# A change to a kernel

A Trainium2 kernel in raw Bass. Each change is traced through the code before it is run; then its result is given, and at the end why.

## The inputs

The reference program's inputs, by name, type and shape:

~~~text
x: float32 [64, 256, 256]
adj: int32 [64, 256, 256]
L0_gnn_W: float32 [256, 256]
L0_gnn_a: float32 [512, 1]
L0_ffn_W_in: float32 [256, 1160]
L0_ffn_conv_w: float32 [640, 4]
L0_ffn_conv_b: float32 [640]
L0_ffn_dt_bias: float32 [8]
L0_ffn_A_log: float32 [8]
L0_ffn_D: float32 [8]
L0_ffn_norm_w: float32 [512]
L0_ffn_W_out: float32 [512, 256]
L0_ffn_W_lin: float32 [256, 256]
L0_ffn_b_lin: float32 [256]
L1_gnn_adj: float32 [1]
L1_gnn_weight: float32 [4, 256, 256]
L1_gnn_bias: float32 [256]
L1_ffn_gate_w: float32 [256, 8]
L1_ffn_gate_b: float32 [8]
L1_ffn_w1: float32 [8, 256, 1024]
L1_ffn_b1: float32 [8, 1024]
L1_ffn_w2: float32 [8, 1024, 256]
L1_ffn_b2: float32 [8, 256]
~~~

## The kernel

This version passes the check below. Parts that the changes do not touch are left out, as marked.

~~~python
from contextlib import ExitStack
import concourse.bass as bass
from concourse import mybir
ALU = mybir.AluOpType
ACT = mybir.ActivationFunctionType
F32 = mybir.dt.float32
BF16 = mybir.dt.bfloat16
I32 = mybir.dt.int32
AX = mybir.AxisListType
P = 128
EPS = 1e-5
NEG_BIG = -9000000000000000.0
NEG_MASK = -1e30
SLOPE = 0.2
def need(eng, sem, n):
    if isinstance(n, int) and n <= 0:
        return
    eng.wait_ge(sem, n)
class Chain:
    def __init__(self, sem, per):
        self.sem, self.per, self.n = sem, per, 0
    def start(self):
        self.n = 0
    def link(self, eng, ins, b, carrier=None):
        self.n += 1
        assert self.n <= self.per
        ins.then_inc(self.sem, 1)
        eng.wait_ge(self.sem, b * self.per + self.n)
        if carrier:
            carrier(eng)
    def end(self):
        assert self.n == self.per, self.n
def graph_mamba_moe(nc, io, out):
    x_d, adj_d, adjt_d = io["x"], io["adj"], io["adjT"]
    NB, N, D = x_d.shape
    T = N // P
    DK = D // P
    DIN = io["L0_ffn_W_out"].shape[0]
    H = io["L0_ffn_D"].shape[0]
    HD = DIN // H
    XB = DIN // P
    CONVC = io["L0_ffn_conv_w"].shape[0]
    TAPS = io["L0_ffn_conv_w"].shape[1]
    NS = (CONVC - DIN) // 2
    CB = CONVC // P
    R = io["L1_gnn_weight"].shape[0]
    E = io["L1_ffn_gate_w"].shape[1]
    FF = io["L1_ffn_w1"].shape[2]
    FB = FF // P
    NT = NB * N
    CAP = -(-5 * NT // (4 * E))
    SLOTS = E * CAP
    TG = 4
    GROUP = TG * P
    EG = CAP // GROUP
    SC = CAP // P
    ROW = D + 4
    assert T == 2 and DK == 2 and XB == 4 and CB == XB + 1 and H == 2 * XB and 2 * NS == P
    assert R == 4 and E == 8 and CAP % GROUP == 0 and EG * TG == SC and NB >= 4
    EXPO = (2, 5, 3, 4)
    TRI = N + P
    ctx = ExitStack()
    with ctx:
        ctx.enter_context(nc.allow_non_contiguous_dma(reason="a few small vectors, one value to a partition"))
        def sb(name, shape, dt=F32):
            return ctx.enter_context(nc.sbuf_tensor(name, shape, dt))
        def sem(name):
            return ctx.enter_context(nc.semaphore(name))
        bank = [ctx.enter_context(nc.psum_tensor(f"bank{i}", [P, 512], F32)) for i in range(8)]
        rows_d = nc.dram_tensor("token_rows", [NT, ROW], F32, kind="Internal").ap()
        ids_d = nc.dram_tensor("slot_ids", [SLOTS + NT, 1], I32, kind="Internal").ap()
        identf = sb("identf", [P, P])
        identb = sb("identb", [P, P], BF16)
        onesb = sb("onesb", [P, P], BF16)
        triub = sb("triub", [P, P], BF16)
        negmask = sb("negmask", [P, P], BF16)
        sel = sb("sel", [72, H, P], BF16)
        selneg = sb("selneg", [72, H, N], BF16)
        ones_row = sb("ones_row", [P, N])
        mhalf = sb("mhalf", [P, T])
        BEATS = 256
# ... lines 82 to 88 left out
        conv_b = sb("conv_b", [P, CB])
        dt_b = sb("dt_b", [H, 1])
        a_log = sb("a_log", [H, 1])
        a_neg = sb("a_neg", [H, 2])
        d_col = sb("d_col", [P, XB])
        norm_w = sb("norm_w", [P, XB])
        w_lin = sb("w_lin", [P, DK, D])
# ... lines 96 to 103 left out
        base = sb("base", [P, E])
        tokf = sb("tokf", [P, T])
        ids_init = sb("ids_init", [P, SLOTS // P], I32)
        def pair(name, dt=F32, n=D):
            return sb(name, [P, 2, n], dt)
        x = pair("x_sb")
# ... lines 110 to 125 left out
        bT, cT = sb("bT", [NS, N]), sb("cT", [NS, N])
        dt_abs, dt_exp, dt_ln = sb("dt_abs", [H, N]), sb("dt_exp", [H, N]), sb("dt_ln", [H, N])
        dt_pos, dt, dA, cs = sb("dt_pos", [H, N]), sb("dt", [H, N]), sb("dA", [H, N]), sb("cs", [H, N])
        cs3 = sb("cs3", [72, N], BF16)
        cs_r, cs_m = sb("cs_r", [H, N]), sb("cs_m", [H, N], BF16)
        xdt = pair("xdt", F32, DIN)
        g = sb("g", [P, TRI + T * H])
        dtT = g[:, TRI:TRI + T * H].rearrange("p (t h) -> p t h", t=T)
        decay = sb("decay", [P, H, TRI])
        junk = decay[:, :, :].rearrange("p h n -> p (h n)")[:, 0:2 * DK * D].rearrange(
            "p (i k d) -> p i k d", i=2, k=DK)
        y, y2 = sb("y", [P, XB, N]), sb("y2", [P, XB, N])
# ... lines 138 to 173 left out
        LO = H * TRI // GROUP
        def hid(f):
            return hid_lo[:, f, :] if f < LO else hid_hi[:, f - LO, :]
        marks = masks[:, :, :, :].rearrange("p t r n -> p (t r n)").bitcast(mybir.dt.uint8)
        isp, isn, isnan = (marks[:, i * TG * D:(i + 1) * TG * D].rearrange("p (j d) -> p j d", d=D) for i in range(3))
        cpos, cneg, czero = sb("cpos", [P, D]), sb("cneg", [P, D]), sb("czero", [P, D])
        loads, built, built_v, prep_pe, prep_v, prep_a = map(
            sem, ("loads", "built", "built_v", "prep_pe", "prep_v", "prep_a"))
        x_in, adj_in, adjt_in = map(sem, ("x_in", "adj_in", "adjt_in"))
        var_ready = [sem(f"var_ready{i}") for i in range(5)]
        rstd_ready = [sem(f"rstd_ready{i}") for i in range(5)]
        ch1, ch1b, ch2, ch3, chr_ = (Chain(sem(n_), k_) for n_, k_ in
                                     (("dve_gat", 5), ("dve_gat_norm", 2), ("dve_mamba", 5), ("dve_rel", 2),
                                      ("dve_route", 15)))
        noedge_ready, xn0_ready, xn0_turned, xn0T_ready, wh_made, wh_ready, s_made, z_ready = map(
            sem, ("noedge_ready", "xn0_ready", "xn0_turned", "xn0T_ready", "wh_made", "wh_ready", "s_made", "z_ready"))
# ... lines 190 to 192 left out
        x1b_ready, proj_made, tap_ready, conv_ready, dt_act, dt_ready, cs_ready, zs_ready, bc_ready, xs_ready = map(
            sem, ("x1b_ready", "proj_made", "tap_ready", "conv_ready", "dt_act", "dt_ready", "cs_ready", "zs_ready",
                  "bc_ready", "xs_ready"))
        g_made, g_ready, x_turned, xdt_ready, expo_made, decay_ready, m_ready, y_made = map(
            sem, ("g_made", "g_ready", "x_turned", "xdt_ready", "expo_made", "decay_ready",
                  "m_ready", "y_made"))
        yd_ready, yz_ready, y2_ready, y2h_ready, y2s_ready, out_made, x2_ready = map(
            sem, ("yd_ready", "yz_ready", "y2_ready", "y2h_ready", "y2s_ready", "out_made", "x2_ready"))
# ... lines 201 to 218 left out
        def by_tile(a):
            return a.rearrange("(t p) d -> p t d", p=P)
        def col(a):
            return a.rearrange("(h o) -> h o", o=1)
# ... lines 223 to 251 left out
        EDMA = 4 * 16
        sites = [0]
        def carry(eng):
            sites[0] += 1
            beat = beats[:, sites[0] % BEATS:sites[0] % BEATS + 1]
            if eng is pool_engine[0]:
                return nc.gpsimd.tensor_tensor(beat, mhalf[:, 0:1], mhalf[:, 0:1], ALU.mult)
            else:
                nc.vector.memset(beat, 0.0)
        pool_engine = [None]
        def rounds(eng, step):
            step(0, None, None)
            step(1, 0, None)
            with eng.Fori(2, NB) as k:
                step(k, k - 1, k - 2)
            step(None, NB - 1, NB - 2)
            step(None, None, NB - 1)
        def expert_groups(eng, body):
            with eng.Fori(0, E // 2 - 1) as r:
                for i in range(2):
                    for q in range(EG):
                        body(r, i, q, False)
            for i in range(2):
                for q in range(EG):
                    body(E // 2 - 1, i, q, i == 1 and q == EG - 1)
        def after(r, i, q):
            if q + 1 < EG:
                return r, i, q + 1
            return (r, 1, 0) if i == 0 else (r + 1, 0, 0)
        def count(r, i, q):
            return 2 * EG * r + EG * i + q
        def count_own(r, i, q):
            return EG * r + (EG * i + q) // 2, (EG * i + q) % 2
        block = ctx.enter_context(nc.Block())
        @block.sync
        def _(sp):
            for dst, src in small:
                sp.dma_start(dst[:] if not isinstance(dst, bass.AP) else dst, src).then_inc(loads, 16)
            def step(b1_, b2_, b3_):
                if b1_ is not None:
                    need(sp, noedge_ready, b1_)
                    sp.dma_start(adj[:], adj_v[b1_]).then_inc(adj_in, 16)
                if b3_ is not None:
                    need(sp, masks_ready, b3_)
                    sp.dma_start(adjt[:], adjt_v[b3_]).then_inc(adjt_in, 16)
                    sp.wait_ge(x3_ready, b3_ + 1)
                    sp.dma_start(x3_v[b3_], row[:, :, 0:D]).then_inc(x3_out, 16)
                    sp.wait_ge(row_ready, b3_ + 1)
                    sp.dma_start(rows_v[b3_], row[:]).then_inc(rows_out, 16)
            def expert_weights(r, i):
                sp.dma_start(w1[i][:], w1_v[2 * r + i]).then_inc(ew_in[i], 16)
                sp.dma_start(w2[i][:], w2_v[2 * r + i]).then_inc(ew_in[i], 16)
                sp.dma_start(b1[i][:], b1_v[2 * r + i]).then_inc(ew_in[i], 16)
                sp.dma_start(b2[i][:], io["L1_ffn_b2"][2 * r + i].partition_broadcast(P)).then_inc(ew_in[i], 16)
            step(0, None, None)
            step(1, 0, None)
            for i in range(2):
                expert_weights(0, i)
            with sp.Fori(2, NB) as k:
                step(k, k - 1, k - 2)
            step(None, NB - 1, NB - 2)
            step(None, None, NB - 1)
            sp.wait_ge(ids_out, 16 * T * NB)
            sp.wait_ge(x3_out, 16 * NB)
            sp.wait_ge(rows_out, 16 * NB)
            for i in range(2):
                sp.dma_start(ids[i][:], ids_v[i]).then_inc(eid_in[i], 16)
            with sp.Fori(1, E // 2) as r:
                for i in range(2):
                    sp.wait_ge(expert_done[i], r)
                    sp.dma_start(ids[i][:], ids_v[2 * r + i]).then_inc(eid_in[i], 16)
                    expert_weights(r, i)
        @block.gpsimd
        def _(pool):
# ... lines 326 to 331 left out
            gp.memset(cs3[:], 0.0)
            for a, v in ((cpos, 1e4), (cneg, -1e4), (czero, 0.0)):
                gp.memset(a[:], v)
            gp.memset(negmask[:], 0.0)
            gp.memset(sel[:], 0.0)
            gp.memset(selneg[:], 0.0)
            gp.memset(identb[:], 0.0)
            gp.memset(identf[:], 0.0).then_inc(built, 1)
            pool.wait_ge(built, 1)
            for a in (identf, identb):
                gp.affine_select(a[:], a[:], [[-1, P]], ALU.not_equal, 1.0, base=0, channel_multiplier=1)
            gp.affine_select(triub[:], onesb[:], [[1, P]], ALU.is_ge, 0.0, base=0, channel_multiplier=-1)
            gp.affine_select(negmask[:], negmask[:], [[1, P]], ALU.is_ge, NEG_MASK, base=0, channel_multiplier=-1)
            for i, part in enumerate((0, 32, 64)):
                if i:
                    pool.wait_ge(built, 1 + i)
                gp.affine_select(sel[:], sel[:], [[-1, H], [0, P]], ALU.not_equal, 1.0, base=-part,
                                 channel_multiplier=1)
                gp.affine_select(selneg[:], selneg[:], [[-1, H], [0, N]], ALU.not_equal, -1.0, base=-part,
                                 channel_multiplier=1).then_inc(built, 1)
            gp.iota(base[:], [[CAP, E]], base=0, channel_multiplier=0, allow_small_or_imprecise_dtypes=True)
            gp.iota(lim[:], [[0, T], [CAP, E]], base=CAP, channel_multiplier=0, allow_small_or_imprecise_dtypes=True)
            gp.iota(rev[:], [[0, T], [-1, E]], base=E, channel_multiplier=0, allow_small_or_imprecise_dtypes=True)
            gp.iota(tokf[:], [[P, T]], base=-N, channel_multiplier=1, allow_small_or_imprecise_dtypes=True)
            gp.iota(ids_init[:], [[1, SLOTS // P]], base=NT, channel_multiplier=SLOTS // P).then_inc(built, 1)
            pool.wait_ge(built, 5)
            pool.dma_start(ids_d[0:SLOTS, :].rearrange("(p f) o -> p (f o)", p=P), ids_init[:]).then_inc(ids_set, 16)
            pool.wait_ge(ids_set, 16)
            def rsqrt(i, b):
                pool.wait_ge(var_ready[i], b + 1)
                gp.tensor_tensor(rstd[i][:], ve[i][:], mhalf[:], ALU.pow).then_inc(rstd_ready[i], 1)
            def step(b1_, b2_, b3_):
                if b1_ is not None:
                    rsqrt(0, b1_)
                if b2_ is not None:
                    if isinstance(b2_, int) and b2_ == 0:
                        pool.wait_ge(loads, 16 * len(small))
                    pool.wait_ge(x1_ready, b2_ + 1)
                    need(pool, x2_ready, b2_)
                    for t in range(T):
                        last = gp.tensor_tensor(x1b[:, t, :], x1[:, t, :], b_lin[:], ALU.add)
                    last.then_inc(x1b_ready, 1)
                if b3_ is not None:
                    pool.wait_ge(x2_ready, b3_ + 1)
                    need(pool, x3_ready, b3_)
                    pool.wait_ge(adjt_in, 16 * (b3_ + 1))
                    need(pool, h_made, 4 * b3_)
                    if b1_ is not None:
                        pool.wait_ge(adj_in, 16 * (b1_ + 1))
                        need(pool, e_ready, b1_)
                    for t in range(T):
                        last = gp.tensor_tensor(x2b[:, t, :], x2[:, t, :], b_rel[:], ALU.add)
                    last.then_inc(x2b_ready, 1)
                    for r in range(R):
                        last = gp.tensor_scalar(masks[:, :, r, :], adjt[:], float(r + 1), None, ALU.is_equal)
                    last.then_inc(masks_ready, 1)
                if b1_ is not None:
                    if b3_ is None:
                        pool.wait_ge(adj_in, 16 * (b1_ + 1))
                        need(pool, e_ready, b1_)
                    gp.tensor_scalar(noedge[:], adj[:], 0.0, NEG_BIG, ALU.is_le, ALU.mult).then_inc(noedge_ready, 1)
                if b3_ is not None:
                    rsqrt(3, b3_)
                if b1_ is not None:
                    rsqrt(1, b1_)
                if b2_ is not None:
                    pool.wait_ge(y2_ready, 2 * b2_ + 2)
                    need(pool, out_made, b2_)
                    gp.tensor_tensor(y2h[:], y2[:, 0:2, :], y2[:, 2:4, :], ALU.add).then_inc(y2h_ready, 1)
                    pool.wait_ge(y2h_ready, b2_ + 1)
                    gp.tensor_tensor(y2s[:], y2h[:, 0, :], y2h[:, 1, :], ALU.add).then_inc(y2s_ready, 1)
                if b2_ is not None:
                    rsqrt(4, b2_)
                if b3_ is not None:
                    pool.wait_ge(slot_ready, b3_ + 1)
                    carry(pool)
                    for t in range(T):
                        gp.indirect_dma_start(
                            ids_d, bass.IndirectOffsetOnAxis(slot[:, t:t + 1], 0), tid[:, t:t + 1], None,
                        ).then_inc(ids_out, 16)
                if b2_ is not None:
                    rsqrt(2, b2_)
# ... lines 414 to 416 left out
            def gather(r, i, q):
                if q == 0:
                    pool.wait_ge(idc_ready, 2 * r + i + 1)
                carry(pool).then_inc(carried, 1)
                for j in range(TG):
                    c = q * TG + j
                    gp.indirect_dma_start(
                        xg[q][:, j, :], None, rows_d, bass.IndirectOffsetOnAxis(idc[i][:, c:c + 1], 0),
                    ).then_inc(gath[q], 16)
            def body(r, i, q, last):
                own, s = count_own(r, i, q)
                if not (isinstance(r, int) and count(r, i, q) >= E * EG - 2):
# ... lines 429 to 447 left out
        def _(act):
            def copy(dst, src):
                return nc.scalar.activation(dst, src, ACT.Copy)
            def tap(c, b):
                src = bank[2][:, 0:N] if c == XB else bank[3 + c // 2][:, (c % 2) * N:(c % 2 + 1) * N]
                return nc.scalar.activation(conv[:, c, :], src, ACT.Identity, bias=conv_b[:, c:c + 1],
                                            scale=conv_w[:, c, TAPS - 1:TAPS])
            act.wait_ge(loads, 16 * len(small))
            nc.scalar.activation(a_neg[:, 0:1], a_log[:], ACT.Exp).then_inc(prep_a, 1)
            def h_part(c, b):
                need(act, gy_made, b)
                act.wait_ge(h_made, 4 * b + c + 1)
                copy(hT[:, 0, 512 * c:512 * (c + 1)], bank[6 + c][:, :]).then_inc(hT_ready, 1)
            def step(b1_, b2_, b3_):
                if b1_ is not None:
                    act.dma_start(x[:], x_v[b1_]).then_inc(x_in, 16)
                if b2_ is not None:
                    act.wait_ge(proj_made, 5 * b2_ + 1)
                    need(act, dt_ready, b2_)
                    v = bank[2][0:H, N:2 * N]
                    nc.scalar.activation(dt_abs[:], v, ACT.Abs, bias=dt_b[:]).then_inc(dt_act, 1)
                    act.wait_ge(dt_act, 3 * b2_ + 1)
                    nc.scalar.activation(dt_exp[:], dt_abs[:], ACT.Exp, scale=-1.0).then_inc(dt_act, 1)
                    need(act, xs_ready, b2_)
                    tap(XB, b2_).then_inc(tap_ready, 1)
# ... lines 473 to 478 left out
                    act.wait_ge(dt_act, 3 * b2_ + 2)
                    nc.scalar.activation(dt_ln[:], dt_exp[:], ACT.Ln, bias=1.0).then_inc(dt_act, 1)
                if b3_ is not None:
                    act.wait_ge(xn2_ready, b3_ + 1)
                    need(act, h_made, 4 * b3_)
                    copy(xp[0][:], xn2[:]).then_inc(part_a, 1)
                if b1_ is not None:
                    act.wait_ge(xn0_turned, b1_ + 1)
                    need(act, s_made, b1_)
                    copy(xn0T[:], bank[0][:, :]).then_inc(xn0T_ready, 1)
                if b3_ is not None:
                    act.wait_ge(part_v, 2 * b3_ + 1)
                    copy(xp[1][:], xr[:]).then_inc(part_a, 1)
                if b2_ is not None:
                    act.wait_ge(proj_made, 5 * b2_ + 4)
                    need(act, yz_ready, 2 * b2_)
                    nc.scalar.activation(zs[:, 0:2, :], bank[5][:, :], ACT.Silu).then_inc(zs_ready, 1)
                    act.wait_ge(proj_made, 5 * b2_ + 5)
                    nc.scalar.activation(zs[:, 2:4, :], bank[2][:, :], ACT.Silu).then_inc(zs_ready, 1)
                    act.wait_ge(conv_ready, 15 * b2_ + 3)
                    need(act, g_made, b2_)
                    nc.scalar.activation(bT[:], conv[0:NS, XB, :], ACT.Silu)
                    nc.scalar.activation(cT[:], conv[NS:P, XB, :], ACT.Silu).then_inc(bc_ready, 1)
                if b3_ is not None:
                    h_part(0, b3_)
# ... lines 504 to 509 left out
                if b1_ is not None:
                    act.wait_ge(s_made, b1_ + 1)
                    copy(s1[:], bank[0][:, N:N + T]).then_inc(s1_ready, 1)
                    act.wait_ge(s1_ready, b1_ + 1)
                    need(act, e_ready, b1_)
# ... lines 515 to 517 left out
                    act.wait_ge(wh_made, b1_ + 1)
                    need(act, hp_made, b1_)
                    copy(wh[:], bank[1][:, :]).then_inc(wh_ready, 1)
                if b2_ is not None:
                    act.wait_ge(g_made, b2_ + 1)
                    need(act, m_ready, 4 * b2_)
                    copy(g[:], bank[5][:, 0:TRI + T * H]).then_inc(g_ready, 1)
                if b3_ is not None:
                    for c in range(2):
                        act.wait_ge(h_made, 4 * b3_ + c + 3)
                        copy(hT[:, 1, 512 * c:512 * (c + 1)], bank[6 + c][:, :]).then_inc(hT_ready, 1)
                if b1_ is not None:
                    act.wait_ge(e_ready, b1_ + 1)
# ... lines 531 to 535 left out
                for h in range(H):
                    if b2_ is not None:
                        act.wait_ge(expo_made, 8 * b2_ + h + 1)
                        if h == 0:
                            need(act, y_made, 2 * b2_)
                        nc.scalar.activation(decay[:, h, :], bank[EXPO[h % 4]][:, 0:TRI], ACT.Exp).then_inc(decay_ready, 1)
                    if h == 3 and b1_ is not None:
                        act.wait_ge(prob_turned, b1_ + 1)
                        need(act, hp_made, b1_)
                        copy(probT[:], bank[0][:, :]).then_inc(probT_ready, 1)
                if b3_ is not None:
                    act.wait_ge(xn3_turned, b3_ + 1)
                    copy(xn3T[:], bank[7][:, :]).then_inc(xn3T_ready, 1)
                if b1_ is not None:
                    act.wait_ge(xn1_turned, b1_ + 1)
                    if b2_ is not None:
                        act.wait_ge(proj_made, 5 * b2_ + 5)
                    copy(xn1T[:], bank[0][:, :]).then_inc(xn1T_ready, 1)
                if b2_ is not None:
                    need(act, y2s_ready, b2_)
# ... lines 556 to 559 left out
                if b3_ is not None:
                    act.wait_ge(lg_ready, b3_ + 1)
                    nc.scalar.activation(ge[:], lg2[:], ACT.Exp).then_inc(ge_ready, 1)
            rounds(act, step)
            def turn(r, i, q):
                for k in range(DK):
                    act.wait_ge(xg_turned, 2 * count(r, i, q) + k + 1)
                    ins = copy(xgT[:, k, :], bank[6 + k][:, :])
                ins.then_inc(xgT_ready, 1)
            def body(r, i, q, last):
                n = count(r, i, q)
                if q == 0:
                    act.wait_ge(ew_in[i], EDMA * (r + 1))
                for f in range(FB):
                    act.wait_ge(up_made, FB * n + f + 1)
                    if f == 0 and not (isinstance(r, int) and n == 0):
                        act.wait_ge(down_made, 2 * n)
                    nc.scalar.activation(hid(f), bank[f % 4][:, :], ACT.Relu, bias=b1[i][:, f:f + 1]).then_inc(hid_ready, 1)
                if not last:
                    turn(*after(r, i, q))
# ... lines 580 to 582 left out
        def _(dve):
            v = nc.vector
            dve.wait_ge(loads, 16 * len(small))
            dve.wait_ge(built, 5)
            for i in range(2):
                for k in range(DK):
                    ins = v.tensor_tensor_reduce(junk[:, i, k, :], w_gat[:, k, :], a_bc[:, i, :], 1.0, 0.0, ALU.mult,
                                                 ALU.add, wa[:, i, k:k + 1])
            ins.then_inc(built_v, 1)
            for c in range(XB):
                ins = v.tensor_scalar(w_out[:, c, :], w_out[:, c, :], norm_w[:, c:c + 1], None, ALU.mult)
            ins.then_inc(prep_v, 1)
            dve.wait_ge(built_v, 1)
            for k in range(DK):
                v.tensor_scalar(wa2[:, k, :], ones_row[:, 0:P], wa[:, 1, k:k + 1], None, ALU.mult)
            dve.wait_ge(prep_a, 1)
            v.tensor_scalar(a_neg[:, 1:2], a_neg[:, 0:1], -1.0, None, ALU.mult).then_inc(prep_v, 1)
            dve.wait_ge(prep_pe, 1)
            for k in range(DK):
                ins = v.tensor_copy(w_outT[:, k, :], bank[k][:, :])
            ins.then_inc(prep_v, 1)
            dve.wait_ge(prep_pe, 2)
            for k in range(2):
                ins = v.tensor_copy(w_proj[:, 2 * k:2 * k + 2, :], bank[2 + k][:, :])
            ins.then_inc(prep_v, 1)
            dve.wait_ge(prep_v, 4)
            def deviation(i, src, chain, b):
                for t in range(T):
                    ins = v.bn_stats(stats[i][:, t, :], src[:, t, :])
                chain.link(dve, ins, b, carry)
                for t in range(T):
                    ins = v.bn_aggr(mv[i][:, t, :], stats[i][:, t, :])
                chain.link(dve, ins, b)
                v.tensor_scalar(ve[i][:], mv[i][:, :, 1], EPS, None, ALU.add).then_inc(var_ready[i], 1)
            def normalise(i, dst, src, done, b):
                dve.wait_ge(rstd_ready[i], b + 1)
                for t in range(T):
                    ins = v.tensor_scalar(dst[:, t, :], src[:, t, :], mv[i][:, t, 0:1], rstd[i][:, t:t + 1],
                                          ALU.subtract, ALU.mult)
                ins.then_inc(done, 1)
            def taps(c, b):
                src = bank[2][:, 0:N] if c == XB else bank[3 + c // 2][:, (c % 2) * N:(c % 2 + 1) * N]
                first = {XB: 0, 0: 3, 1: 6, 2: 9, 3: 12}[c]
                for k in range(1, TAPS):
                    v.scalar_tensor_tensor(conv[:, c, k:N], src[:, 0:N - k], conv_w[:, c, TAPS - 1 - k:TAPS - k],
                                           conv[:, c, k:N], ALU.mult, ALU.add).then_inc(conv_ready, 1)
                    dve.wait_ge(conv_ready, 15 * b + first + k)
            def weigh(pairs, b):
                for j in pairs:
                    dve.wait_ge(decay_ready, 8 * b + 2 * j + 2)
                    v.tensor_tensor(decay[:, 2 * j:2 * j + 2, :], decay[:, 2 * j:2 * j + 2, :],
                                    g[:, 0:TRI].unsqueeze(1).broadcast_to([P, 2, TRI]), ALU.mult).then_inc(m_ready, 1)
            def remainder(b):
                dve.wait_ge(part_a, 2 * b + 1)
                v.tensor_tensor(xr[:], xn2[:], xp[0][:], ALU.subtract).then_inc(part_v, 1)
            def step(b1_, b2_, b3_):
# ... lines 639 to 654 left out
                if b2_ is not None:
# ... lines 656 to 666 left out
                    ins = v.tensor_tensor(dt[:], dt_pos[:], dt_ln[:], ALU.add)
                    ins.then_inc(dt_ready, 1)
                    dve.wait_ge(dt_ready, b2_ + 1)
                    ch2.link(dve, v.tensor_scalar(dA[:], dt[:], a_neg[:, 1:2], None, ALU.mult), b2_)
                    ch2.link(dve, v.tensor_tensor_scan(cs[:], ones_row[0:H, :], dA[:], 0.0, ALU.mult, ALU.add), b2_)
                    need(dve, expo_made, 8 * b2_)
                    ch2.link(dve, v.tensor_copy(cs3[0:H, :], cs[:]), b2_)
                    ch2.link(dve, v.tensor_tensor(cs_r[:], cs[:], cs3[0:H, :], ALU.subtract), b2_)
                    v.tensor_copy(cs3[32:32 + H, :], cs_r[:])
                    ch2.link(dve, v.tensor_copy(cs_m[:], cs_r[:]), b2_)
                    v.tensor_tensor(cs3[64:64 + H, :], cs_r[:], cs_m[:], ALU.subtract).then_inc(cs_ready, 1)
                elif b3_ is not None:
                    dve.wait_ge(part_a, 2 * b3_ + 2)
                    v.tensor_tensor(xp[2][:], xr[:], xp[1][:], ALU.subtract).then_inc(part_v, 1)
                if b1_ is not None:
# ... lines 682 to 690 left out
                    ch1.link(dve, ins, b1_)
                    v.tensor_scalar(nmax[:], emax[:], -1.0, None, ALU.mult).then_inc(e_ready, 1)
                if b2_ is not None:
                    dve.wait_ge(g_ready, b2_ + 1)
                    need(dve, y_made, 2 * b2_)
                    for t in range(T):
                        dve.wait_ge(x_turned, 2 * b2_ + t + 1)
                        ins = v.tensor_tensor(xdt[:, t, :].rearrange("p (h c) -> p h c", h=H),
                                              bank[3 + t][:, :].rearrange("p (h c) -> p h c", h=H),
                                              dtT[:, t, :].unsqueeze(2).broadcast_to([P, H, HD]), ALU.mult)
                        ins.then_inc(xdt_ready, 1)
                    weigh(range(0, 2), b2_)
                if b3_ is not None:
# ... lines 704 to 732 left out
                if b2_ is not None:
                    for u in range(2):
                        dve.wait_ge(y_made, 2 * b2_ + 1 + u)
                        if u == 0:
                            need(dve, out_made, b2_)
# ... lines 738 to 797 left out
            def normalise_group(r, i, q):
                own, s = count_own(r, i, q)
                if q == 0:
                    dve.wait_ge(eid_in[i], 16 * (r + 1))
                dve.wait_ge(gath[q], 16 * TG * (2 * r + i + 1))
                if not (isinstance(r, int) and count(r, i, q) == 0):
                    dve.wait_ge(xg_turned, 2 * count(r, i, q))
                for j in range(TG):
                    ins = v.tensor_scalar(xgn[:, j, :], xg[q][:, j, 0:D], xg[q][:, j, D:D + 1], xg[q][:, j, D + 1:D + 2],
                                          ALU.subtract, ALU.mult)
                ins.then_inc(xgn_ready, 1)
            def clamp_ids(r, i):
                dve.wait_ge(eid_in[i], 16 * (r + 1))
                v.tensor_scalar(idc[i][:], ids[i][:], float(NT - 1), None, ALU.min).then_inc(idc_ready, 1)
            def body(r, i, q, last):
                n = count(r, i, q)
                own, s = count_own(r, i, q)
# ... lines 815 to 836 left out
                for mask, value in ((isp, cpos), (isn, cneg), (isnan, czero)):
                    che.link(dve, v.copy_predicated(yo[s][:], mask, value[:].unsqueeze(1).broadcast_to([P, TG, D])),
                             n, carry)
                v.tensor_tensor(yo[s][:], yo[s][:], xg[q][:, :, 0:D], ALU.add).then_inc(yo_ready, 1)
            def last_round(r):
                return isinstance(r, int) and r == E // 2 - 1
# ... lines 843 to 845 left out
        @block.tensor
        def _(pe):
            mm, turn = nc.tensor.matmul, nc.tensor.transpose
            pe.wait_ge(built, 5)
            pe.wait_ge(prep_v, 1)
            for k in range(DK):
                for c in range(XB):
                    ins = turn(bank[k][:, c * P:(c + 1) * P], w_out[:, c, k * P:(k + 1) * P], identf[:])
            ins.then_inc(prep_pe, 1)
            pe.wait_ge(prep_v, 3)
            for c in range(XB):
                for k in range(DK):
                    ins = mm(bank[2 + c // 2][:, (c % 2) * D:(c % 2 + 1) * D], w_outT[:, k, c * P:(c + 1) * P],
                             w_lin[:, k, :], start=k == 0, stop=k == DK - 1)
            ins.then_inc(prep_pe, 1)
            pe.wait_ge(prep_v, 4)
            def turn_pair(dst, src):
                for k in range(DK):
                    for t in range(T):
                        ins = turn(dst[:, k * N + t * P:k * N + (t + 1) * P], src[:, t, k * P:(k + 1) * P], identf[:])
                return ins
            def project(dst, first, width=P):
                for k in range(DK):
                    ins = mm(dst, w_in[:, k, first:first + width], xn1T[:, k, :], start=k == 0, stop=k == DK - 1)
                return ins
            def expo(heads, b):
                pe.wait_ge(cs_ready, b + 1)
                for h in heads:
                    if h == 0:
                        pe.wait_ge(zs_ready, 2 * b + 2)
                    elif h == 1:
                        pe.wait_ge(g_ready, b + 1)
                    elif h in (2, 3):
                        pe.wait_ge(xdt_ready, 2 * b + h - 1)
                    else:
                        pe.wait_ge(decay_ready, 8 * b + h - 3)
                    o = bank[EXPO[h % 4]]
                    for first, width, s, l in ((0, N, 0, 0), (N, TRI - N, P, P)):
                        mm(o[:, first:first + width], sel[:, h, :], cs3[:, l:N], start=True, stop=False)
                        mm(o[:, first:first + P], identb[:], negmask[:], start=False, stop=False,
                           skip_group_check=True)
                        ins = mm(o[:, first:first + width], cs3[:, s:s + P], selneg[:, h, 0:width], start=False,
                                 stop=True)
                    ins.then_inc(expo_made, 1)
            def step(b1_, b2_, b3_):
                if b2_ is not None:
                    pe.wait_ge(xn1T_ready, b2_ + 1)
# ... lines 893 to 941 left out
                                             stop=t == T - 1 and part == 2)
                            ins.then_inc(h_made, 1)
                if b2_ is not None:
                    pe.wait_ge(dt_ready, b2_ + 1)
                    pe.wait_ge(zs_ready, 2 * b2_ + 1)
                    pe.wait_ge(bc_ready, b2_ + 1)
                    mm(bank[5][:, 0:N], bT[:, 0:P], cT[:], start=True, stop=True)
                    mm(bank[5][:, N:TRI], bT[:, P:N], cT[:, P:N], start=True, stop=True)
                    for t in range(T):
                        ins = turn(bank[5][:, TRI + t * H:TRI + (t + 1) * H], dt[:, t * P:(t + 1) * P],
                                   identf[0:H, 0:H])
                    ins.then_inc(g_made, 1)
                    pe.wait_ge(xs_ready, b2_ + 1)
                    for t in range(T):
                        for c in range(XB):
                            ins = turn(bank[3 + t][:, c * P:(c + 1) * P], xs[:, c, t * P:(t + 1) * P], identf[:])
                        ins.then_inc(x_turned, 1)
                if b2_ is not None:
                    expo(range(0, 4), b2_)
                if b3_ is not None:
                    pe.wait_ge(hT_ready, 4 * b3_ + 4)
# ... lines 963 to 985 left out
                if b2_ is not None:
                    pe.wait_ge(decay_ready, 8 * b2_ + 8)
                    for j in range(XB):
                        pe.wait_ge(m_ready, 4 * b2_ + j + 1)
                        for t, first, past in ((0, 0, N), (1, N, TRI)):
                            for i in range(2):
# ... lines 992 to 995 left out
                        if j % 2:
                            ins.then_inc(y_made, 1)
                if b3_ is not None:
                    pe.wait_ge(xn3_ready, b3_ + 1)
# ... lines 1000 to 1032 left out
            def turn_group(r, i, q):
                n = count(r, i, q)
                pe.wait_ge(xgn_ready, n + 1)
                if not (isinstance(r, int) and n == 0):
                    pe.wait_ge(xgT_ready, n)
                for k in range(DK):
                    for j in range(TG):
                        ins = turn(bank[6 + k][:, j * P:(j + 1) * P], xgn[:, j, k * P:(k + 1) * P], identf[:])
                    ins.then_inc(xg_turned, 1)
# ... lines 1042 to 1066 left out
INPUTS = ['x', 'adj', 'L0_gnn_W', 'L0_gnn_a', 'L0_ffn_W_in', 'L0_ffn_conv_w', 'L0_ffn_conv_b', 'L0_ffn_dt_bias',
# ... lines 1068 to 1070 left out
def kernel(**inputs):
# ... lines 1072 to 1078 left out
    for name, a in given.items():
        arrays[f"in_{name}"] = a
        io[name] = nc.dram_tensor(f"in_{name}", a.shape, mybir.dt.from_np(a.dtype), kind="ExternalInput").ap()
# ... lines 1082 to 1085 left out
    out = nc.dram_tensor("out", (tokens + slots, d), F32, kind="ExternalOutput").ap()
# ... lines 1087 to 1090 left out
~~~

## The check

Each version is built for the chip and then run in the instruction-level simulator with its race detector on. The run must end, and the outputs must be finite and agree with the reference within bounds. A version can fail by a data race, a semaphore race, a deadlock, NaN or inf, wrong values, a read of memory that it has not written, or a refusal by the build. The simulator fills memory that was never written with NaN and refuses most reads of bytes that still belong to an earlier tile. The race detector takes semaphore waits and drains, with what follows from them, as order. Queue order serves between TensorE's matmuls and transposes, except in the row-tile case below; on another engine it does not order a compute instruction's write after an earlier compute instruction's read, whatever the distance. It also counts as data races, when nothing orders them, two engines on one PSUM bank and 32-partition quadrant, reads included; two matmuls from different row tiles of one tiling mode into one bank and quadrant; and two Pool instructions in which different Q7 cores both read or both write the same 16 partitions, the cores being counted from each operand's start partition. A wait on an engine's compute instruction covers its earlier compute instructions. Most reads of SBUF or PSUM bytes last written under another tensor's name are refused, padding included.

## Change 1, to the kernel above

~~~diff
--- before.py
+++ after.py
@@ -10,7 +10,8 @@
 P = 128
 EPS = 1e-5
 NEG_BIG = -9000000000000000.0
-NEG_MASK = -1e30
+BIG = 1e30
+STEP = 3
 SLOPE = 0.2
 def need(eng, sem, n):
     if isinstance(n, int) and n <= 0:
@@ -70,12 +71,9 @@
         rows_d = nc.dram_tensor("token_rows", [NT, ROW], F32, kind="Internal").ap()
         ids_d = nc.dram_tensor("slot_ids", [SLOTS + NT, 1], I32, kind="Internal").ap()
         identf = sb("identf", [P, P])
-        identb = sb("identb", [P, P], BF16)
         onesb = sb("onesb", [P, P], BF16)
         triub = sb("triub", [P, P], BF16)
-        negmask = sb("negmask", [P, P], BF16)
-        sel = sb("sel", [72, H, P], BF16)
-        selneg = sb("selneg", [72, H, N], BF16)
+        sel = sb("sel", [P, T, H, P], BF16)
         ones_row = sb("ones_row", [P, N])
         mhalf = sb("mhalf", [P, T])
         BEATS = 256
@@ -89,7 +87,7 @@
         conv_b = sb("conv_b", [P, CB])
         dt_b = sb("dt_b", [H, 1])
         a_log = sb("a_log", [H, 1])
-        a_neg = sb("a_neg", [H, 2])
+        a_exp = sb("a_exp", [H, 1])
         d_col = sb("d_col", [P, XB])
         norm_w = sb("norm_w", [P, XB])
         w_lin = sb("w_lin", [P, DK, D])
@@ -126,11 +124,14 @@
         bT, cT = sb("bT", [NS, N]), sb("cT", [NS, N])
         dt_abs, dt_exp, dt_ln = sb("dt_abs", [H, N]), sb("dt_exp", [H, N]), sb("dt_ln", [H, N])
         dt_pos, dt, dA, cs = sb("dt_pos", [H, N]), sb("dt", [H, N]), sb("dA", [H, N]), sb("cs", [H, N])
-        cs3 = sb("cs3", [72, N], BF16)
+        cs3 = sb("cs3", [P, N], BF16)
         cs_r, cs_m = sb("cs_r", [H, N]), sb("cs_m", [H, N], BF16)
         xdt = pair("xdt", F32, DIN)
-        g = sb("g", [P, TRI + T * H])
+        GW = TRI + 2 * T * H
+        g = sb("g", [P, GW])
+        gmask = sb("gmask", [P, GW])
         dtT = g[:, TRI:TRI + T * H].rearrange("p (t h) -> p t h", t=T)
+        csT = g[:, TRI + T * H:GW].rearrange("p (t h) -> p t h", t=T)
         decay = sb("decay", [P, H, TRI])
         junk = decay[:, :, :].rearrange("p h n -> p (h n)")[:, 0:2 * DK * D].rearrange(
             "p (i k d) -> p i k d", i=2, k=DK)
@@ -177,13 +178,13 @@
         marks = masks[:, :, :, :].rearrange("p t r n -> p (t r n)").bitcast(mybir.dt.uint8)
         isp, isn, isnan = (marks[:, i * TG * D:(i + 1) * TG * D].rearrange("p (j d) -> p j d", d=D) for i in range(3))
         cpos, cneg, czero = sb("cpos", [P, D]), sb("cneg", [P, D]), sb("czero", [P, D])
-        loads, built, built_v, prep_pe, prep_v, prep_a = map(
-            sem, ("loads", "built", "built_v", "prep_pe", "prep_v", "prep_a"))
+        loads, built, strip_done, built_v, prep_pe, prep_v, prep_a = map(
+            sem, ("loads", "built", "strip_done", "built_v", "prep_pe", "prep_v", "prep_a"))
         x_in, adj_in, adjt_in = map(sem, ("x_in", "adj_in", "adjt_in"))
         var_ready = [sem(f"var_ready{i}") for i in range(5)]
         rstd_ready = [sem(f"rstd_ready{i}") for i in range(5)]
         ch1, ch1b, ch2, ch3, chr_ = (Chain(sem(n_), k_) for n_, k_ in
-                                     (("dve_gat", 5), ("dve_gat_norm", 2), ("dve_mamba", 5), ("dve_rel", 2),
+                                     (("dve_gat", 5), ("dve_gat_norm", 2), ("dve_mamba", 4), ("dve_rel", 2),
                                       ("dve_route", 15)))
         noedge_ready, xn0_ready, xn0_turned, xn0T_ready, wh_made, wh_ready, s_made, z_ready = map(
             sem, ("noedge_ready", "xn0_ready", "xn0_turned", "xn0T_ready", "wh_made", "wh_ready", "s_made", "z_ready"))
@@ -193,8 +194,8 @@
         x1b_ready, proj_made, tap_ready, conv_ready, dt_act, dt_ready, cs_ready, zs_ready, bc_ready, xs_ready = map(
             sem, ("x1b_ready", "proj_made", "tap_ready", "conv_ready", "dt_act", "dt_ready", "cs_ready", "zs_ready",
                   "bc_ready", "xs_ready"))
-        g_made, g_ready, x_turned, xdt_ready, expo_made, decay_ready, m_ready, y_made = map(
-            sem, ("g_made", "g_ready", "x_turned", "xdt_ready", "expo_made", "decay_ready",
+        sum_made, g_made, g_ready, x_turned, xdt_ready, expo_made, decay_ready, m_ready, y_made = map(
+            sem, ("sum_made", "g_made", "g_ready", "x_turned", "xdt_ready", "expo_made", "decay_ready",
                   "m_ready", "y_made"))
         yd_ready, yz_ready, y2_ready, y2h_ready, y2s_ready, out_made, x2_ready = map(
             sem, ("yd_ready", "yz_ready", "y2_ready", "y2h_ready", "y2s_ready", "out_made", "x2_ready"))
@@ -332,29 +333,46 @@
             gp.memset(cs3[:], 0.0)
             for a, v in ((cpos, 1e4), (cneg, -1e4), (czero, 0.0)):
                 gp.memset(a[:], v)
-            gp.memset(negmask[:], 0.0)
+            gp.memset(gmask[:], 1.0)
             gp.memset(sel[:], 0.0)
-            gp.memset(selneg[:], 0.0)
-            gp.memset(identb[:], 0.0)
             gp.memset(identf[:], 0.0).then_inc(built, 1)
             pool.wait_ge(built, 1)
-            for a in (identf, identb):
-                gp.affine_select(a[:], a[:], [[-1, P]], ALU.not_equal, 1.0, base=0, channel_multiplier=1)
+            gp.affine_select(identf[:], identf[:], [[-1, P]], ALU.not_equal, 1.0, base=0, channel_multiplier=1)
             gp.affine_select(triub[:], onesb[:], [[1, P]], ALU.is_ge, 0.0, base=0, channel_multiplier=-1)
-            gp.affine_select(negmask[:], negmask[:], [[1, P]], ALU.is_ge, NEG_MASK, base=0, channel_multiplier=-1)
-            for i, part in enumerate((0, 32, 64)):
-                if i:
-                    pool.wait_ge(built, 1 + i)
-                gp.affine_select(sel[:], sel[:], [[-1, H], [0, P]], ALU.not_equal, 1.0, base=-part,
-                                 channel_multiplier=1)
-                gp.affine_select(selneg[:], selneg[:], [[-1, H], [0, N]], ALU.not_equal, -1.0, base=-part,
-                                 channel_multiplier=1).then_inc(built, 1)
+            for first in (0, N):
+                last = gp.affine_select(gmask[:, first:first + P], gmask[:, first:first + P], [[1, P]], ALU.is_ge, 0.0,
+                                        base=0, channel_multiplier=-1)
+            last.then_inc(built, 1)
+            pool.wait_ge(built, 2)
+            done = 0
+            for t, lo, hi, skip, first in ((1, 0, 32, 8, 0), (1, 32, 64, 8, 24), (0, 64, P, 8, 0)):
+                part = sel[lo:hi, t, :, :]
+                edge = cs3[lo:hi, t * P:(t + 1) * P]
+                gp.memset(part, 1.0)
+                gp.affine_select(edge, edge, [[1, P]], ALU.is_ge, BIG, base=STEP * (skip - first),
+                                 channel_multiplier=-STEP).then_inc(strip_done, 1)
+                pool.wait_ge(strip_done, done + 1)
+                gp.affine_select(part, part, [[0, H], [1, P]], ALU.is_ge, 0.0, base=STEP * (skip - first),
+                                 channel_multiplier=-STEP).then_inc(strip_done, 1)
+                pool.wait_ge(strip_done, done + 2)
+                gp.affine_select(part, part, [[0, H], [-1, P]], ALU.is_ge, 0.0, base=STEP * (first - skip) + STEP - 1,
+                                 channel_multiplier=STEP).then_inc(strip_done, 1)
+                pool.wait_ge(strip_done, done + 3)
+                gp.affine_select(part, part, [[0, H], [0, P]], ALU.is_ge, 0.0, base=-skip,
+                                 channel_multiplier=1).then_inc(strip_done, 1)
+                done += 4
+                pool.wait_ge(strip_done, done)
+            for part in (0, 32, 64):
+                gp.affine_select(sel[:], sel[:], [[0, T], [-1, H], [0, P]], ALU.not_equal, 1.0, base=-part,
+                                 channel_multiplier=1).then_inc(strip_done, 1)
+                done += 1
+                pool.wait_ge(strip_done, done)
             gp.iota(base[:], [[CAP, E]], base=0, channel_multiplier=0, allow_small_or_imprecise_dtypes=True)
             gp.iota(lim[:], [[0, T], [CAP, E]], base=CAP, channel_multiplier=0, allow_small_or_imprecise_dtypes=True)
             gp.iota(rev[:], [[0, T], [-1, E]], base=E, channel_multiplier=0, allow_small_or_imprecise_dtypes=True)
             gp.iota(tokf[:], [[P, T]], base=-N, channel_multiplier=1, allow_small_or_imprecise_dtypes=True)
             gp.iota(ids_init[:], [[1, SLOTS // P]], base=NT, channel_multiplier=SLOTS // P).then_inc(built, 1)
-            pool.wait_ge(built, 5)
+            pool.wait_ge(built, 3)
             pool.dma_start(ids_d[0:SLOTS, :].rearrange("(p f) o -> p (f o)", p=P), ids_init[:]).then_inc(ids_set, 16)
             pool.wait_ge(ids_set, 16)
             def rsqrt(i, b):
@@ -453,7 +471,7 @@
                 return nc.scalar.activation(conv[:, c, :], src, ACT.Identity, bias=conv_b[:, c:c + 1],
                                             scale=conv_w[:, c, TAPS - 1:TAPS])
             act.wait_ge(loads, 16 * len(small))
-            nc.scalar.activation(a_neg[:, 0:1], a_log[:], ACT.Exp).then_inc(prep_a, 1)
+            nc.scalar.activation(a_exp[:], a_log[:], ACT.Exp).then_inc(prep_a, 1)
             def h_part(c, b):
                 need(act, gy_made, b)
                 act.wait_ge(h_made, 4 * b + c + 1)
@@ -518,10 +536,6 @@
                     act.wait_ge(wh_made, b1_ + 1)
                     need(act, hp_made, b1_)
                     copy(wh[:], bank[1][:, :]).then_inc(wh_ready, 1)
-                if b2_ is not None:
-                    act.wait_ge(g_made, b2_ + 1)
-                    need(act, m_ready, 4 * b2_)
-                    copy(g[:], bank[5][:, 0:TRI + T * H]).then_inc(g_ready, 1)
                 if b3_ is not None:
                     for c in range(2):
                         act.wait_ge(h_made, 4 * b3_ + c + 3)
@@ -538,7 +552,11 @@
                         act.wait_ge(expo_made, 8 * b2_ + h + 1)
                         if h == 0:
                             need(act, y_made, 2 * b2_)
-                        nc.scalar.activation(decay[:, h, :], bank[EXPO[h % 4]][:, 0:TRI], ACT.Exp).then_inc(decay_ready, 1)
+                            act.wait_ge(g_ready, b2_ + 1)
+                        o = bank[EXPO[h % 4]]
+                        nc.scalar.activation(decay[:, h, 0:N], o[:, 0:N], ACT.Exp, bias=csT[:, 0, h:h + 1], scale=-1.0)
+                        nc.scalar.activation(decay[:, h, N:TRI], o[:, N:TRI], ACT.Exp, bias=csT[:, 1, h:h + 1],
+                                             scale=-1.0).then_inc(decay_ready, 1)
                     if h == 3 and b1_ is not None:
                         act.wait_ge(prob_turned, b1_ + 1)
                         need(act, hp_made, b1_)
@@ -583,7 +601,7 @@
         def _(dve):
             v = nc.vector
             dve.wait_ge(loads, 16 * len(small))
-            dve.wait_ge(built, 5)
+            dve.wait_ge(built, 3)
             for i in range(2):
                 for k in range(DK):
                     ins = v.tensor_tensor_reduce(junk[:, i, k, :], w_gat[:, k, :], a_bc[:, i, :], 1.0, 0.0, ALU.mult,
@@ -596,7 +614,6 @@
             for k in range(DK):
                 v.tensor_scalar(wa2[:, k, :], ones_row[:, 0:P], wa[:, 1, k:k + 1], None, ALU.mult)
             dve.wait_ge(prep_a, 1)
-            v.tensor_scalar(a_neg[:, 1:2], a_neg[:, 0:1], -1.0, None, ALU.mult).then_inc(prep_v, 1)
             dve.wait_ge(prep_pe, 1)
             for k in range(DK):
                 ins = v.tensor_copy(w_outT[:, k, :], bank[k][:, :])
@@ -605,7 +622,7 @@
             for k in range(2):
                 ins = v.tensor_copy(w_proj[:, 2 * k:2 * k + 2, :], bank[2 + k][:, :])
             ins.then_inc(prep_v, 1)
-            dve.wait_ge(prep_v, 4)
+            dve.wait_ge(prep_v, 3)
             def deviation(i, src, chain, b):
                 for t in range(T):
                     ins = v.bn_stats(stats[i][:, t, :], src[:, t, :])
@@ -630,8 +647,9 @@
             def weigh(pairs, b):
                 for j in pairs:
                     dve.wait_ge(decay_ready, 8 * b + 2 * j + 2)
-                    v.tensor_tensor(decay[:, 2 * j:2 * j + 2, :], decay[:, 2 * j:2 * j + 2, :],
-                                    g[:, 0:TRI].unsqueeze(1).broadcast_to([P, 2, TRI]), ALU.mult).then_inc(m_ready, 1)
+                    v.scalar_tensor_tensor(decay[:, 2 * j:2 * j + 2, :], decay[:, 2 * j:2 * j + 2, :], 1.0,
+                                           g[:, 0:TRI].unsqueeze(1).broadcast_to([P, 2, TRI]), ALU.min,
+                                           ALU.mult).then_inc(m_ready, 1)
             def remainder(b):
                 dve.wait_ge(part_a, 2 * b + 1)
                 v.tensor_tensor(xr[:], xn2[:], xp[0][:], ALU.subtract).then_inc(part_v, 1)
@@ -667,8 +685,9 @@
                     ins = v.tensor_tensor(dt[:], dt_pos[:], dt_ln[:], ALU.add)
                     ins.then_inc(dt_ready, 1)
                     dve.wait_ge(dt_ready, b2_ + 1)
-                    ch2.link(dve, v.tensor_scalar(dA[:], dt[:], a_neg[:, 1:2], None, ALU.mult), b2_)
-                    ch2.link(dve, v.tensor_tensor_scan(cs[:], ones_row[0:H, :], dA[:], 0.0, ALU.mult, ALU.add), b2_)
+                    ch2.link(dve, v.tensor_scalar(dA[:], dt[:], a_exp[:], None, ALU.mult), b2_)
+                    v.tensor_tensor_scan(cs[:], ones_row[0:H, :], dA[:], 0.0, ALU.mult, ALU.add).then_inc(sum_made, 1)
+                    dve.wait_ge(sum_made, b2_ + 1)
                     need(dve, expo_made, 8 * b2_)
                     ch2.link(dve, v.tensor_copy(cs3[0:H, :], cs[:]), b2_)
                     ch2.link(dve, v.tensor_tensor(cs_r[:], cs[:], cs3[0:H, :], ALU.subtract), b2_)
@@ -691,6 +710,8 @@
                     ch1.link(dve, ins, b1_)
                     v.tensor_scalar(nmax[:], emax[:], -1.0, None, ALU.mult).then_inc(e_ready, 1)
                 if b2_ is not None:
+                    dve.wait_ge(g_made, b2_ + 1)
+                    v.tensor_tensor(g[:], bank[5][:, 0:GW], gmask[:], ALU.mult).then_inc(g_ready, 1)
                     dve.wait_ge(g_ready, b2_ + 1)
                     need(dve, y_made, 2 * b2_)
                     for t in range(T):
@@ -846,19 +867,19 @@
         @block.tensor
         def _(pe):
             mm, turn = nc.tensor.matmul, nc.tensor.transpose
-            pe.wait_ge(built, 5)
+            pe.wait_ge(built, 3)
             pe.wait_ge(prep_v, 1)
             for k in range(DK):
                 for c in range(XB):
                     ins = turn(bank[k][:, c * P:(c + 1) * P], w_out[:, c, k * P:(k + 1) * P], identf[:])
             ins.then_inc(prep_pe, 1)
-            pe.wait_ge(prep_v, 3)
+            pe.wait_ge(prep_v, 2)
             for c in range(XB):
                 for k in range(DK):
                     ins = mm(bank[2 + c // 2][:, (c % 2) * D:(c % 2 + 1) * D], w_outT[:, k, c * P:(c + 1) * P],
                              w_lin[:, k, :], start=k == 0, stop=k == DK - 1)
             ins.then_inc(prep_pe, 1)
-            pe.wait_ge(prep_v, 4)
+            pe.wait_ge(prep_v, 3)
             def turn_pair(dst, src):
                 for k in range(DK):
                     for t in range(T):
@@ -880,13 +901,8 @@
                     else:
                         pe.wait_ge(decay_ready, 8 * b + h - 3)
                     o = bank[EXPO[h % 4]]
-                    for first, width, s, l in ((0, N, 0, 0), (N, TRI - N, P, P)):
-                        mm(o[:, first:first + width], sel[:, h, :], cs3[:, l:N], start=True, stop=False)
-                        mm(o[:, first:first + P], identb[:], negmask[:], start=False, stop=False,
-                           skip_group_check=True)
-                        ins = mm(o[:, first:first + width], cs3[:, s:s + P], selneg[:, h, 0:width], start=False,
-                                 stop=True)
-                    ins.then_inc(expo_made, 1)
+                    mm(o[:, 0:N], sel[:, 0, h, :], cs3[:], start=True, stop=True)
+                    mm(o[:, N:TRI], sel[:, 1, h, :], cs3[:, P:N], start=True, stop=True).then_inc(expo_made, 1)
             def step(b1_, b2_, b3_):
                 if b2_ is not None:
                     pe.wait_ge(xn1T_ready, b2_ + 1)
@@ -942,20 +958,22 @@
                                              stop=t == T - 1 and part == 2)
                             ins.then_inc(h_made, 1)
                 if b2_ is not None:
-                    pe.wait_ge(dt_ready, b2_ + 1)
-                    pe.wait_ge(zs_ready, 2 * b2_ + 1)
-                    pe.wait_ge(bc_ready, b2_ + 1)
-                    mm(bank[5][:, 0:N], bT[:, 0:P], cT[:], start=True, stop=True)
-                    mm(bank[5][:, N:TRI], bT[:, P:N], cT[:, P:N], start=True, stop=True)
-                    for t in range(T):
-                        ins = turn(bank[5][:, TRI + t * H:TRI + (t + 1) * H], dt[:, t * P:(t + 1) * P],
-                                   identf[0:H, 0:H])
-                    ins.then_inc(g_made, 1)
                     pe.wait_ge(xs_ready, b2_ + 1)
                     for t in range(T):
                         for c in range(XB):
                             ins = turn(bank[3 + t][:, c * P:(c + 1) * P], xs[:, c, t * P:(t + 1) * P], identf[:])
                         ins.then_inc(x_turned, 1)
+                    pe.wait_ge(zs_ready, 2 * b2_ + 1)
+                    pe.wait_ge(bc_ready, b2_ + 1)
+                    pe.wait_ge(sum_made, b2_ + 1)
+                    mm(bank[5][:, 0:N], bT[:, 0:P], cT[:], start=True, stop=True)
+                    mm(bank[5][:, N:TRI], bT[:, P:N], cT[:, P:N], start=True, stop=True)
+                    for t in range(T):
+                        turn(bank[5][:, TRI + t * H:TRI + (t + 1) * H], dt[:, t * P:(t + 1) * P], identf[0:H, 0:H])
+                    for t in range(T):
+                        ins = turn(bank[5][:, TRI + (T + t) * H:TRI + (T + t + 1) * H], cs[:, t * P:(t + 1) * P],
+                                   identf[0:H, 0:H])
+                    ins.then_inc(g_made, 1)
                 if b2_ is not None:
                     expo(range(0, 4), b2_)
                 if b3_ is not None:
~~~

### Trace

1. Hunks in order.
 - Constants: `NEG_MASK` goes, `BIG = 1e30` and `STEP = 3` come.
 - Buffers: `identb`, `negmask`, `selneg` go; `sel` becomes `[P, T, H, P]`; `a_neg` becomes `a_exp [H,1]`; `cs3` grows to 128 rows; `g` grows to `GW`; `gmask` and `csT` are new.
 - Semaphores: `strip_done` and `sum_made` are new; `dve_mamba` drops from 5 to 4 links.
 - Pool setup: strips are built in `sel` and `cs3`, triangles in `gmask`; `built` totals 3.
 - ACT: writes `a_exp`, loses the `g` copy, and does two Exps per head with a `csT` bias.
 - DVE: `prep_v` totals 3, `weigh` uses min then mult, the scan increments `sum_made`, and `g` is made from bank 5.
 - PE: `built` and `prep_v` counts change, `expo` uses two matmuls, x turns come before the `g` block, and `cs` is turned into bank 5.

2. Setup counts. `built` gets 1 on the `identf` memset, 2 on the second `gmask` select, 3 on `ids_init`. Pool, DVE and PE all wait for 3, and that covers every earlier Pool instruction. `prep_v`: `w_out` 1, `w_outT` 2, `w_proj` 3. PE waits 1, 2, 3 and DVE waits 3. These agree. `a_exp` is written by ACT with `prep_a`, and `dve.wait_ge(prep_a, 1)` remains before any use.

3. Do the offset strip instructions race between Q7 cores? With `lo=32`, core 0 works on partitions 32..47, which core 2 wrote in `gp.memset(sel[:], 0.0)` and `gp.memset(cs3[:], 0.0)`. Those are covered by `pool.wait_ge(built, 1)`; the `gmask`, `triub` and `identf` selects by `pool.wait_ge(built, 2)`. Inside a trip, `gp.memset(part, 1.0)` and the edge select share a start partition, so the cores match. Then comes a wait at done+1, +2, +3 and `done`: trip one 1..4, trip two 5..8, trip three 9..12. The full-height selects take 13, 14, 15, each waited for. The Trainium skill warns that consecutive Pool instructions are no barrier between cores; every change of start partition here has a wait on the previous instruction.

4. Strip values, first trip (t=1, rows 0..31, skip 8, first 0). Put i = p-8. The edge value is l - 3i: kept if ≥0, else BIG. For p<8, i is negative, so nothing is filled. The sel tests are s - 3i ≥ 0 and 3i + 2 - s ≥ 0, leaving s in 3i..3i+2; the last zeroes p<8. Thus rows 8..31 serve s = 0..71.
 Second trip (rows 32..63, first 24): i = p-8+24, so rows 40..63 have i = 24..47, s = 72..127. At p=0..7, i is 16..23, and BIG lands in `cs3` rows 32..39, columns 128 on. Is that left there? `v.tensor_copy(cs3[32:32 + H, :], cs_r[:])` overwrites all 256 columns before `cs_ready`, so no.
 Third trip (t=0, rows 64..127): rows 72..127, i = 0..55, s 0..127 from i = 0..42; higher rows have empty sel.
 Each s belongs to exactly one strip row per t.

5. Is the exponent right? For t=0, `cs3[:]` columns 128..255 in rows 72..127 stay 0, so those l are unmasked, as they should be. For t=1, `sel[:,1]` is zero in rows 72..127 and `cs3[:, P:N]` carries the second set. Rows h, 32+h, 64+h hold 1 and add the three parts of cs[l]. With positive `a_exp`, `exp(-o + csT)` is exp(cs[s] - cs[l]), the old decay. Where l < 3i the argument is about -1e30, giving 0. Products 0·BIG are 0.

6. The strips leave l = 3i..s-1 unmasked, at most two columns. There the Exp exceeds 1; `ALU.min` with 1.0 bounds it, and `g` is 0 there through `gmask`. `gmask` is zeroed where l < s in columns 0..127 and 256..383, matching N=256, TRI=384. Elsewhere it is 1, including the dt and cs columns. The min leaves l ≥ s alone up to rounding. Values agree; only an enormous two-step dA could make a transient inf.

7. Operands. GW = 384 + 32 = 416 columns, inside one 512-column bank. Bank 5 is fully written: 0..255, 256..383, dt at 384..399, cs at 400..415. The multiply takes one PSUM and one SBUF input, which the Trainium skill permits on VectorE. The `scalar_tensor_tensor` argument order matches `taps`. The ACT biases are `[P,1]` fp32. Space shrinks: 6656 bytes of old masks against 4096 + 1664 + 64.

8. Chain: links are dA, cs3, cs_r, cs_m, which is 4. The scan has its own increment and `dve.wait_ge(sum_made, b2_ + 1)`, so `cs` is complete before the copy. PE's dropped `dt_ready` wait is replaced by `sum_made`, a later DVE increment.

9. Overwrites across batches. Batch b+1's `dt` and `cs` writes follow DVE's own `dve.wait_ge(g_made, b2_ + 1)` of batch b, after PE's last turn. Does the DVE write of `g` pass earlier DVE reads of it, which queue order does not cover? Batch b has `dve.wait_ge(y_made, 2 * b2_ + 1 + u)`, and PE reached that after `m_ready` 4b+4, the last `weigh`. ACT's bias reads end before `decay_ready` 8b+8, which `weigh` awaits. Both hold without the removed `need(act, m_ready, ...)`.

10. Bank 5. PE's g matmuls still wait for `zs_ready` 2b+1. The DVE read follows `g_made`. Head 1's expo waits for `g_ready`, now incremented by that DVE read, and ACT reads bank 5 only after `expo_made`. So DVE and ACT do not meet there. The Trainium skill says the second `start` clears bits, not data, so the first half of each expo bank survives. The cs turns use the same rows as the dt turns.

11. Removed ACT waits: `g_made` and `m_ready`. `decay` writes keep `need(act, y_made, 2 * b2_)`, and bT/cT keep `need(act, g_made, b2_)`. The first Exp of a head has no increment, but the second covers it; PE's bank reuse by `decay_ready` counts still 8 per batch.

12. Deadlock? PE now needs `xs_ready` before g. DVE waits for `g_made` after `e_ready`; directly afterwards it needed `x_turned`, hence `xs_ready`, already in the old order. So xs cannot depend on later DVE work. ACT awaits `e_ready` before its Exps, and DVE signals that before the g wait. `g_ready` then needs PE's g block, which awaits no decay of this batch. Batch 0, a middle k and the last batch have the same shape. Banks 3 and 4 are overwritten only after `xs_ready`, as before; the xs writer is left out.

13. Weighing: no fault follows from the printed lines. The riskiest new access is DVE's write of `g` over readers on two engines, closed by the `y_made` and `decay_ready` waits. The remaining doubt is in left-out lines and in a transient overflow. The forecast is that the version will pass.

Verdict before the run: it passes the check (chance of passing: 83 in 100).

### Result

The version passed the check. It also gave the right result on a Trainium2 chip.

## Why change 1 passed

A near version failed with a data race:

~~~text
RaceCondition: Serialization hazard (Pool instruction with Q7 core 2 writing SBUF partitions 32-47 then Pool instruction with Q7 core 0 writing SBUF partitions 32-47): the earlier instruction is Pool instruction #20 and engine Pool is only synchronized with Pool instructions through #15 when the current instruction issues; two Q7 cores both reading, or both writing, the same 16 SBUF partitions at the same time can corrupt data and hang the Pool engine (seen on trn2 hardware). Make the Pool engine wait for the earlier instruction's completion before it issues the current one.
Earlier instruction:
[cut]
~~~

From that version to this one (the hunks that bear on the fault; 3 others are left out):

~~~diff
--- before.py
+++ after.py
@@ -179,6 +179,6 @@
         isp, isn, isnan = (marks[:, i * TG * D:(i + 1) * TG * D].rearrange("p (j d) -> p j d", d=D) for i in range(3))
         cpos, cneg, czero = sb("cpos", [P, D]), sb("cneg", [P, D]), sb("czero", [P, D])
-        loads, built, built_v, prep_pe, prep_v, prep_a = map(
-            sem, ("loads", "built", "built_v", "prep_pe", "prep_v", "prep_a"))
+        loads, built, strip_done, built_v, prep_pe, prep_v, prep_a = map(
+            sem, ("loads", "built", "strip_done", "built_v", "prep_pe", "prep_v", "prep_a"))
         x_in, adj_in, adjt_in = map(sem, ("x_in", "adj_in", "adjt_in"))
         var_ready = [sem(f"var_ready{i}") for i in range(5)]
@@ -341,26 +341,31 @@
             gp.affine_select(triub[:], onesb[:], [[1, P]], ALU.is_ge, 0.0, base=0, channel_multiplier=-1)
             for first in (0, N):
-                gp.affine_select(gmask[:, first:first + P], gmask[:, first:first + P], [[1, P]], ALU.is_ge, 0.0, base=0,
-                                 channel_multiplier=-1)
-            strips = ((1, 0, 32, 8, 0), (1, 32, 64, 8, 24), (0, 64, P, 8, 0))
-            for t, lo, hi, skip, first in strips:
-                gp.memset(sel[lo:hi, t, :, :], 1.0)
-                last = gp.affine_select(cs3[lo:hi, t * P:(t + 1) * P], cs3[lo:hi, t * P:(t + 1) * P], [[1, P]],
-                                        ALU.is_ge, BIG, base=STEP * (skip - first), channel_multiplier=-STEP)
+                last = gp.affine_select(gmask[:, first:first + P], gmask[:, first:first + P], [[1, P]], ALU.is_ge, 0.0,
+                                        base=0, channel_multiplier=-1)
             last.then_inc(built, 1)
             pool.wait_ge(built, 2)
-            for t, lo, hi, skip, first in strips:
-                gp.affine_select(sel[lo:hi, t, :, :], sel[lo:hi, t, :, :], [[0, H], [1, P]], ALU.is_ge, 0.0,
-                                 base=STEP * (skip - first), channel_multiplier=-STEP)
-                gp.affine_select(sel[lo:hi, t, :, :], sel[lo:hi, t, :, :], [[0, H], [-1, P]], ALU.is_ge, 0.0,
-                                 base=STEP * (first - skip) + STEP - 1, channel_multiplier=STEP)
-                last = gp.affine_select(sel[lo:hi, t, :, :], sel[lo:hi, t, :, :], [[0, H], [0, P]], ALU.is_ge, 0.0,
-                                        base=-skip, channel_multiplier=1)
-            last.then_inc(built, 1)
-            pool.wait_ge(built, 3)
+            done = 0
+            for t, lo, hi, skip, first in ((1, 0, 32, 8, 0), (1, 32, 64, 8, 24), (0, 64, P, 8, 0)):
+                part = sel[lo:hi, t, :, :]
+                edge = cs3[lo:hi, t * P:(t + 1) * P]
+                gp.memset(part, 1.0)
+                gp.affine_select(edge, edge, [[1, P]], ALU.is_ge, BIG, base=STEP * (skip - first),
+                                 channel_multiplier=-STEP).then_inc(strip_done, 1)
+                pool.wait_ge(strip_done, done + 1)
+                gp.affine_select(part, part, [[0, H], [1, P]], ALU.is_ge, 0.0, base=STEP * (skip - first),
+                                 channel_multiplier=-STEP).then_inc(strip_done, 1)
+                pool.wait_ge(strip_done, done + 2)
+                gp.affine_select(part, part, [[0, H], [-1, P]], ALU.is_ge, 0.0, base=STEP * (first - skip) + STEP - 1,
+                                 channel_multiplier=STEP).then_inc(strip_done, 1)
+                pool.wait_ge(strip_done, done + 3)
+                gp.affine_select(part, part, [[0, H], [0, P]], ALU.is_ge, 0.0, base=-skip,
+                                 channel_multiplier=1).then_inc(strip_done, 1)
+                done += 4
+                pool.wait_ge(strip_done, done)
             for part in (0, 32, 64):
-                last = gp.affine_select(sel[:], sel[:], [[0, T], [-1, H], [0, P]], ALU.not_equal, 1.0, base=-part,
-                                        channel_multiplier=1)
-            last.then_inc(built, 1)
+                gp.affine_select(sel[:], sel[:], [[0, T], [-1, H], [0, P]], ALU.not_equal, 1.0, base=-part,
+                                 channel_multiplier=1).then_inc(strip_done, 1)
+                done += 1
+                pool.wait_ge(strip_done, done)
             gp.iota(base[:], [[CAP, E]], base=0, channel_multiplier=0, allow_small_or_imprecise_dtypes=True)
             gp.iota(lim[:], [[0, T], [CAP, E]], base=CAP, channel_multiplier=0, allow_small_or_imprecise_dtypes=True)
~~~

The easiest place to break is the Pool setup of `sel` and `cs3`. Full-height instructions start at partition 0, so core 2 serves partitions 32-47. An instruction on `sel[32:64]` starts at 32, so core 0 serves those same partitions.

The rule comes from the message and from the check's description: two cores both writing the same 16 partitions need a completion wait between them, and cores count from the operand's start. The Trainium skill agrees that consecutive Pool instructions are no barrier.

In the near version the strip loop ran directly after the selects, with `pool.wait_ge(built, 2)` only behind it. The message has core 2 writing 32-47 before core 0, with Pool synchronized through #15 only. The pair is likely a full-height select, such as one on `gmask`, followed by `gp.memset(sel[lo:hi, t, :, :], 1.0)` with lo=32. A strip at 0:32 reaches only cores 0 and 1, so it cannot be the earlier side.

This version puts `pool.wait_ge(built, 2)` ahead of the loop and ends each trip with `pool.wait_ge(strip_done, done)`. The values are 4, 8 and 12, then 13, 14 and 15 for the full-height selects. Every change of start partition therefore follows a completed instruction.

The values hold too: `ALU.min` with 1.0 bounds the at most two unmasked columns, and `gmask` zeroes them.

The trace in hindsight. The forecast was right, and step 3 decided it by taking the strips' shifted start partitions through the waits 1..15. Its counts recompute, as do the 416 columns, the 4 chain links and the 6656 bytes of old masks.

Step 10 is false in "ACT reads bank 5 only after `expo_made`". ACT also reads it in `nc.scalar.activation(zs[:, 0:2, :], bank[5][:, :], ACT.Silu)`, after `proj_made` 5b+4. `zs_ready` 2b+1 orders that read before the g matmuls.

Step 12 leaned partly on the left-out writer of `xs`. The pass settles that no deadlock arises and that no transient overflow spoils the tested values.

To carry over. When Pool setup moves from full-height operands to partition slices starting elsewhere, recount the Q7 cores from each operand's start, and check for a completion wait at every change of start partition, including the first slice after the full-height instructions.
